# A change to a kernel

A Trainium2 kernel in raw Bass. Each change is traced through the code before it is run; then its result is given, and at the end why.

## The inputs

From the reference program:

~~~python
kernel_name = 'mk_prb_d2_jaxref_r4_1a1d88'
~~~

The reference program's inputs, by name, type and shape:

~~~text
L0_attn_x: float32 [8, 512, 256]
L0_attn_Wq: float32 [256, 256]
L0_attn_Wk: float32 [256, 256]
L0_attn_Wv: float32 [256, 256]
L0_attn_Wg: float32 [256, 256]
L0_attn_Wgt: float32 [256, 16]
L0_attn_Wo: float32 [256, 256]
L0_ffn_gate_w: float32 [256, 8]
L0_ffn_w1: float32 [8, 256, 128]
L0_ffn_w2: float32 [8, 128, 256]
L0_ffn_w3: float32 [8, 256, 128]
L1_attn_W_in: float32 [1024, 256]
L1_attn_conv_w: float32 [512, 1, 4]
L1_attn_conv_b: float32 [512]
L1_attn_W_x: float32 [33, 512]
L1_attn_W_dt: float32 [512, 1]
L1_attn_b_dt: float32 [512]
L1_attn_A_log: float32 [512, 16]
L1_attn_D_param: float32 [512]
L1_attn_W_out: float32 [256, 512]
L1_ffn_gamma_light: float32 [256]
L1_ffn_wq_light: float32 [256, 512]
L1_ffn_wkv_light: float32 [256, 1024]
L1_ffn_wo_light: float32 [512, 256]
L1_ffn_q_routing_token: float32 [256]
L1_ffn_kv_routing_token: float32 [256]
L1_ffn_gamma_heavy: float32 [256]
L1_ffn_wq_heavy: float32 [256, 512]
L1_ffn_wkv_heavy: float32 [1024, 256]
L1_ffn_wo_heavy: float32 [512, 256]
~~~

## The kernel

This version passes the check below. Parts that the changes do not touch are left out, as marked.

~~~python
from contextlib import ExitStack
import numpy as np
import concourse.bass as bass
from concourse import mybir
from concourse.alu_op_type import AluOpType as ALU
F32 = mybir.dt.float32
ACT = mybir.ActivationFunctionType
X_AXIS = mybir.AxisListType.X
P = 128
B, T, D = 8, 512, 256
NT = T // P
ND = D // P
H, HD, CH = 16, 16, 64
HG = 4
E, HID = 8, 128
EG = 2
DI, DS, CONV = 512, 16, 4
NB = DI // P
AH, DH = 8, 64
HIDA = AH * DH
NA = HIDA // P
NQ = 256
# ... lines 23 to 26 left out
class Own:
    def __init__(self, eng, sem):
        self.eng, self.sem, self.n = eng, sem, 0
    def __call__(self, ins):
        ins.then_inc(self.sem, 1)
        self.n += 1
        return self.n
    def need(self, n):
        self.eng.wait_ge(self.sem, n)
    def now(self, ins):
        self.need(self(ins))
# ... lines 38 to 47 left out
def layer0(nc, x, w, scr, PB, const, load_ln_exp):
    ctx = ExitStack()
    with ctx:
        def sb(name, shape):
            return ctx.enter_context(nc.sbuf_tensor(name, [P, *shape], F32))
        Wqk, Wvg, Wsm = sb("Wqk", [ND, 2 * D]), sb("Wvg", [ND, 2 * D]), sb("Wsm", [ND, H + E])
        Wo, W1, W3 = sb("Wo", [ND, D]), sb("W1", [ND, E, HID]), sb("W3", [ND, E, HID])
# ... lines 55 to 58 left out
        tri, bdmask, before = sb("tri", [CH]), sb("bdmask", [CH]), sb("before", [E, E])
        half = sb("half", [P])
        XI = sb("XI", [NT, D])
        X, XN, XT = sb("X", [NT, D]), sb("XN", [NT, D]), sb("XT", [ND, T])
# ... lines 63 to 74 left out
        S, kvm, sdec = sb("S", [2 * NT, D]), sb("kvm", [2, D]), sb("sdec", [D])
# ... lines 76 to 78 left out
        S2 = sb("S2", [NT])
# ... lines 80 to 85 left out
        over = {n: ctx.enter_context(nc.semaphore("a_" + n)) for n in ("x_in", "x1_st", "xn2_st", "s_st")}
        with nc.Block() as block:
            @block.sync
            def _(sp):
                loads = [
                    (Wqk[:, :, 0:D], w["L0_attn_Wq"].rearrange("(k p) n -> p k n", p=P)),
                    (Wqk[:, :, D:2 * D], w["L0_attn_Wk"].rearrange("(k p) n -> p k n", p=P)),
                    (Wvg[:, :, 0:D], w["L0_attn_Wv"].rearrange("(k p) n -> p k n", p=P)),
                    (Wvg[:, :, D:2 * D], w["L0_attn_Wg"].rearrange("(k p) n -> p k n", p=P)),
                    (Wsm[:, :, 0:H], w["L0_attn_Wgt"].rearrange("(k p) n -> p k n", p=P)),
                    (Wsm[:, :, H:H + E], w["L0_ffn_gate_w"].rearrange("(k p) n -> p k n", p=P)),
                    (Wo[:], w["L0_attn_Wo"].rearrange("(k p) n -> p k n", p=P)),
                    (W2[:], w["L0_ffn_w2"].rearrange("e p n -> p e n")),
                    (tok[:], w["L1_ffn_q_routing_token"].rearrange("(o d) -> o d", o=1).broadcast_to([P, D])),
                ]
                for k in range(ND):
                    for dst, name in ((W1, "L0_ffn_w1"), (W3, "L0_ffn_w3")):
                        loads.append((dst[:, k], w[name][:, k * P:(k + 1) * P, :].rearrange("e p n -> p e n")))
                sp.dma_start(XI[:], x[0].rearrange("(t p) d -> p t d", p=P)).then_inc(over["x_in"], 16)
                for dst, src in loads:
                    sp.dma_start(dst, src).then_inc(s["w_in"], 16)
                sp.wait_ge(s["w_in"], 16 * len(loads))
            @block.gpsimd
            def _(pool):
                own = Own(pool, s["own_g"])
                for t, v in ((Qp, 0.0), (Kp, 0.0), (suffix, 1.0), (prefix, 1.0), (chunk0, 1.0),
# ... lines 112 to 117 stand in the diff
                own.now(pool.affine_select(out=suffix[:], in_=suffix[:], compare_op=ALU.is_gt, fill=0.0, base=0,
                                       pattern=[[-1, P]], channel_multiplier=1))
                own.now(pool.affine_select(out=prefix[:], in_=prefix[:], compare_op=ALU.is_ge, fill=0.0, base=0,
                                       pattern=[[1, P]], channel_multiplier=-1))
                for c in range(2):
                    own.now(pool.affine_select(out=tri[c * CH:(c + 1) * CH], in_=tri[c * CH:(c + 1) * CH],
                                           compare_op=ALU.is_ge, fill=0.0, base=0,
                                           pattern=[[1, CH]], channel_multiplier=-1))
                for r in range(4):
                    q = bdmask[32 * r:32 * r + 32]
                    own.now(pool.memset(q, 0.0))
                    own.now(pool.memset(q[:, HD * r:HD * (r + 1)], 1.0))
                own.now(pool.affine_select(out=before[:], in_=before[:], compare_op=ALU.is_gt, fill=0.0, base=0,
                                       pattern=[[1, E], [-1, E]], channel_multiplier=0))
                own.now(pool.memset(suffix[CH:P, 0:CH], 0.0))
                own.now(pool.memset(prefix[0:CH, CH:P], 0.0))
        clear(nc, s)
        ident = const["ident"]
        with nc.Fori(0, B) as b:
          with nc.Block() as block:
            @block.sync
            def _(sp):
                def rows_of(name, t):
                    return scr[name][bass.ds(b, 1), t * P:(t + 1) * P, :].rearrange("o p d -> p (o d)")
                for t in range(NT):
                    if t == NT - 1:
                        sp.wait_ge(s["y_v"], EG * t + 1)
                        sp.dma_start(XI[:], x[bass.ds((b + 1) % B, 1), :, :].rearrange("o (t p) d -> p (o t) d", p=P)) \
                          .then_inc(over["x_in"], 16)
                    sp.wait_ge(s["x1_v"], t + 1)
                    sp.dma_start(rows_of("x1", t), X[:, t]).then_inc(over["x1_st"], 16)
                    sp.wait_ge(s["xn2_v"], t + 1)
                    sp.dma_start(rows_of("xn2", t), XN[:, t]).then_inc(over["xn2_st"], 16)
                sp.wait_ge(s["s_v"], NT)
                sp.dma_start(scr["s"][bass.ds(b, 1), :, :].rearrange("o p t -> p (o t)"), S2[:]) \
                  .then_inc(over["s_st"], 16)
            @block.gpsimd
            def _(pool):
                def power(out, base, after, value):
                    pool.wait_ge(s[after], value)
                    pool.tensor_tensor(out, base, half[:, 0:base.shape[1]], ALU.pow).then_inc(s["pow_g"], 1)
                def gates(t):
                    if t >= 2:
                        pool.wait_ge(s["arg_ps"], 2 * (t - 1))
                    pool.tensor_tensor(gU[:, t % 2], bc(gt[:, t], CH), mid(tri[:], H), ALU.mult) \
                        .then_inc(s["gU_g"], 1)
                def mask_decay(t):
                    pool.wait_ge(s["dec_raw"], 2 * (t + 1))
                    pool.tensor_tensor(dec[:, t], dec[:, t], mid(tri[:], H), ALU.mult).then_inc(s["dec_g"], 1)
                power(rstd[:], ve[:], "var", 1)
                pool.wait_ge(s["gt_v"], 1)
                gates(0)
                gates(1)
                gates(2)
                mask_decay(0)
                gates(3)
                power(rfac[:].rearrange("p t c -> p (t c)"), ssq[:].rearrange("p t c -> p (t c)"), "ssq_v", 1)
                for t in range(1, NT):
                    mask_decay(t)
                for t in range(NT):
                    power(hr[:, t], hs[:, t], "hs_v", t + 1)
                    power(rstd[:, t:t + 1], ve[:, t:t + 1], "var", t + 2)
            @block.tensor
            def _(pe):
                def mm(out, lhsT, rhs, start=True, stop=True):
                    return pe.matmul(out, lhsT, rhs, start=start, stop=stop)
# ... lines 184 to 247 left out
                def outer(t):
# ... lines 249 to 255 left out
                    for c in range(2 if t < NT - 1 else 1):
                        rows = slice(c * CH, (c + 1) * CH)
# ... lines 258 to 288 left out
                for t in range(NT):
# ... lines 290 to 293 left out
                    for c in range(2):
                        rows = slice(c * CH, (c + 1) * CH)
# ... lines 296 to 298 left out
                    for c in range(2):
                        rows, n = slice(c * CH, (c + 1) * CH), 2 * t + c
# ... lines 301 to 324 left out
            def _(act):
# ... lines 326 to 341 left out
                for t in range(NT):
# ... lines 343 to 345 left out
                    for i, dst in enumerate((Qp, Kp)):
                        src = PB[2 + t % 2][:, i * D:(i + 1) * D]
# ... lines 348 to 379 left out
                for t in range(NT):
# ... lines 381 to 387 left out
                    act.activation(OGT[:, :, t * P:(t + 1) * P], PB[0][:, 0:D].rearrange("p (k i) -> p k i", k=ND),
                                   ACT.Copy).then_inc(s["ogT_sb"], 1)
            @block.vector
            def _(dve):
                own = Own(dve, s["own_v"])
                def layernorm_stats(X, t0, t1):
                    for t in range(t0, t1):
                        own(dve.bn_stats(st[:, t], X[:, t]))
                    own.need(own.n)
                    for t in range(t0, t1):
                        own(dve.bn_aggr(mv[:, t], st[:, t]))
                    own.need(own.n)
                    dve.tensor_scalar(ve[:, t0:t1], mv[:, t0:t1, 1], LN_EPS, None, ALU.add).then_inc(s["var"], 1)
                def normalise(X, t):
                    return dve.tensor_scalar(XN[:, t], X[:, t], mv[:, t, 0:1], rstd[:, t:t + 1],
                                             ALU.subtract, ALU.mult)
# ... lines 404 to 410 stand in the diff
                dve.tensor_copy(XT[:, 1], PB[1][:]).then_inc(s["xT_sb"], 1)
                dve.wait_ge(s["sm_ps"], 1)
                dve.tensor_copy(SM[:].rearrange("p t h -> p (t h)"), PB[6][:, 0:NT * (H + E)]).then_inc(s["sm_tm"], 1)
                dve.wait_ge(s["sm_tm"], 1)
                dve.wait_ge(s["glog_a"], 1)
                own.now(dve.tensor_scalar(la[:], SM[:, :, 0:H], 0.0, None, ALU.min))
                own.now(dve.tensor_tensor(le[:], la[:], ll[:], ALU.subtract))
                dve.tensor_scalar(gt[:], le[:], 1.0 / 16.0, None, ALU.mult).then_inc(s["gt_v"], 1)
                own.now(dve.tensor_reduce(gm[:], SM[:, :, H:H + E], X_AXIS, ALU.max))
# ... lines 420 to 488 left out
                def hidden(n):
# ... lines 490 to 493 left out
                    for e in range(4):
                        q = dve.scalar_tensor_tensor(out=HH[:, n % 2, e], in0=PB[3][:, e * HID:(e + 1) * HID],
                                                     scalar=SC[:, t, 4 * g + e:4 * g + e + 1], in1=HS[:, n % 2, e],
                                                     op0=ALU.mult, op1=ALU.mult)
                    q.then_inc(s["h_v"], 1)
                def add_experts(n):
                    t = n // EG
# ... lines 501 to 514 stand in the diff
                dve.wait_ge(s["sc_v"], 1)
                decayed(0)
                state(0)
                for t in range(NT):
                    hidden(EG * t)
# ... lines 520 to 523 left out
                    own.now(dve.tensor_tensor(o, PB[0][:, D:2 * D].rearrange("p (h e) -> p h e", h=H),
                                              bc(ER[:, 1, t], HD), ALU.mult))
                    own.now(dve.tensor_tensor(O[:, t], O[:, t], PB[0][:, 0:D], ALU.add))
                    dve.tensor_scalar(O[:, t], O[:, t], fq[:, t:t + 1], None, ALU.mult).then_inc(s["o_v"], 1)
# ... lines 528 to 535 left out
                    dve.tensor_tensor(O[:, t], O[:, t], SG[:, t], ALU.mult).then_inc(s["og_v"], 1)
# ... lines 537 to 542 left out
                    dve.tensor_tensor(X[:, t], X[:, t], PB[0][:, D:2 * D], ALU.add).then_inc(s["x1_v"], 1)
                    if t < NT - 1:
                        state(t + 1)
                    dve.wait_ge(s["x1_v"], t + 1)
                    layernorm_stats(X, t, t + 1)
                next_input(NT - 1)
          clear(nc, s)
        with nc.Block() as block:
# ... lines 551 to 560 stand in the diff
        s0, es, mins, part = sb("s0", [B, NT]), sb("es", [B, NT]), sb("mins", [B, NT]), sb("part", [B])
        first, kinv, keys = sb("first", [B]), sb("kinv", [P]), sb("keys", [B, NT])
        rows = sb("rows", [P])
        s = {n: ctx.enter_context(nc.semaphore("r_" + n)) for n in
             "s_in const_g es_a mins_v part_v r_ps keys_v rows_ps rows_v stored".split()}
        with nc.Block() as block:
# ... lines 567 to 587 stand in the diff
                for i in range(1, ROUTE_ITERS):
                    pe.wait_ge(s["part_v"], i)
                    pe.matmul(PB[i % 2][:, 0:B], kinv[:], part[:], start=True, stop=True).then_inc(s["r_ps"], 1)
                pe.wait_ge(s["keys_v"], 1)
                pe.transpose(PB[2][0:B * NT, 0:P], keys[:].rearrange("p b t -> p (b t)"), const["ident"][:]) \
# ... lines 593 to 598 stand in the diff
                    if i > 1:
                        dve.wait_ge(s["r_ps"], i - 1)
                    r = first[:] if i == 1 else PB[(i - 1) % 2][:, 0:B]
                    if i == ROUTE_ITERS:
                        dve.tensor_tensor(keys[:], es[:], bc(r, NT), ALU.min).then_inc(s["keys_v"], 1)
                        break
                    dve.tensor_tensor(mins[:], es[:], bc(r, NT), ALU.min).then_inc(s["mins_v"], 1)
                    dve.wait_ge(s["mins_v"], i)
                    dve.tensor_reduce(part[:], mins[:], X_AXIS, ALU.add).then_inc(s["part_v"], 1)
                dve.wait_ge(s["rows_ps"], 1)
                dve.tensor_copy(rows[0:B * NT], PB[2][0:B * NT, 0:P]).then_inc(s["rows_v"], 1)
# ... lines 610 to 613 left out
def layer1(nc, out, w, scr, PB, const, load_ln_exp):
    SLOTS = 3
    NSC = DS * 2
    NQT = NQ // P
# ... lines 618 to 636 left out
    with ExitStack() as ctx:
        def sb(name, shape):
            return ctx.enter_context(nc.sbuf_tensor(name, [P, *shape], F32))
        Win, Wx, Wout = sb("Win", [ND, 2 * DI]), sb("Wx", [NB, 2 * DS + 1]), sb("Wout", [NB, D])
        cw, cb, Wdt, bdt, Dp = sb("cw", [NB, CONV]), sb("cb", [NB]), sb("Wdt", [NB]), sb("bdt", [NB]), sb("Dp", [NB])
        A = sb("A", [NB, DS])
        Wq, Wk, Wv = ([sb(f"W{n}{i}", [ND, HIDA]) for i in range(2)] for n in "qkv")
        Wo = [sb(f"Wao{i}", [NA, D]) for i in range(2)]
        gamma = sb("gamma", [2, ND])
        before = sb("before1", [T + 3 * P])
        half = sb("half1", [NT])
        X = sb("X1", [NT, D])
        XT, XRT = sb("XT1", [ND, T]), sb("XRT", [ND, T])
        XR = sb("XR", [NT, D])
        O, OT = XR[:, 0:2].rearrange("p t d -> p (t d)"), XR[:, 2:4].rearrange("p t d -> p (t d)")
        U, SZ, DEL, DU = (sb(n, [NB, T]) for n in ("U", "SZ", "DEL", "DU"))
# ... lines 653 to 660 left out
        Wxdt = sb("Wxdt", [NB, P])
        DA, HB2, HC = sb("DA", [2, 2, T]), sb("HB", [2, 2, T]), sb("HC", [3, 2, T])
        HB = [HB2[:, 0], HB2[:, 1], XT[:]]
        KR, KC = sb("KR", [T]), sb("KC", [NT])
        ahead, ties = sb("ahead", [NT]), sb("ties", [NT])
        numbers, SelT = sb("numbers", [NQ]), sb("SelT", [NQT, T])
        XG = KR[:].rearrange("p (k q) -> p k q", k=ND)
        ssq, fx = sb("ssq1", [NT]), sb("fx", [NT])
        Q = [sb("Qa0", [4, T]), sb("Qa1", [4, NQ])]
        K, V = ([sb(f"{n}{i}", [4, T]) for i in range(2)] for n in ("Ka", "Va"))
        XN = V[0][:, 0:2].rearrange("p a (c d) -> p (a c) d", d=D)
        act_junk, KJ = sb("act_junk", [2, D]), HC[:, 0]
# ... lines 673 to 754 stand in the diff
                sp.dma_start(scr["ssm"][:], SSM[0:2 * DS + 1]).then_inc(s["ssm_st"], 16)
                sp.wait_ge(s["ssm_st"], 16)
                for st in range(DS):
                    if st >= SLOTS:
                        sp.wait_ge(s["dbu_g"], 2 * (st - SLOTS + 1))
                        sp.wait_ge(s["hc_v"], 2 * (st - SLOTS + 1))
                    sp.dma_start(BC[:, st % SLOTS], scr["ssm"][1 + st:2 * DS + 1:DS, :].unsqueeze(0)
                                 .broadcast_to([P, 2, T])).then_inc(s[f"bc_in{st % SLOTS}"], 16)
                following = bass.ds((b + 1) % B, 1)
                sp.wait_ge(s["av_ps"], 2 * NT)
                sp.dma_start(XN, scr["xn2"][following, :, :].rearrange("o (t p) d -> p (o t) d", p=P)) \
                  .then_inc(over["xn_in"], 16)
                sp.wait_ge(s["pj_ps"], len(proj))
                sp.dma_start(KC[:], scr["key"][following, :, :].rearrange("o p t -> p (o t)")) \
                  .then_inc(over["key_in"], 16)
                sp.dma_start(KR[:], scr["keyrow"][following, :].broadcast_to([P, T])).then_inc(over["key_in"], 16)
                for t in range(NT):
                    sp.wait_ge(s["x_v"], t + 1)
                    sp.dma_start(out[bass.ds(b, 1), t * P:(t + 1) * P, :].rearrange("o p d -> p (o d)"), X[:, t]) \
                      .then_inc(over["out_st"], 16)
# ... lines 775 to 784 left out
            @block.gpsimd
            def _(pool):
                pool.memset(XP[:, :, 0:CONV - 1], 0.0).then_inc(s["pad_g"], 1)
                pool.wait_ge(s["ssq_v"], 1)
                pool.tensor_tensor(fx[:], ssq[:], half[:], ALU.pow).then_inc(s["pow_g"], 1)
                pool.wait_ge(s["rank_v"], 1)
                for t in range(NT):
                    pool.tensor_scalar(Sel[:, t], numbers[:], ahead[:, t:t + 1], None, ALU.is_equal) \
                        .then_inc(s["sel_g"], 1)
                for n in range(NSC + 2):
                    if n < NSC:
                        st, g = divmod(n, 2)
# ... lines 797 to 802 stand in the diff
                                           ALU.mult).then_inc(s["dbu_g"], 1)
                    if n == 2:
                        pool.wait_ge(s["skip_v"], NB)
                    if n >= 2 and not added_by_dve(n - 2):
                        add_state(pool, n - 2, "add_g")
            @block.tensor
            def _(pe):
                def mm(out, lhsT, rhs, start=True, stop=True):
                    return pe.matmul(out, lhsT, rhs, start=start, stop=stop)
                pe.wait_ge(over["xn_in"], 16 * (b + 1))
                for t in range(NT):
                    for k in range(ND):
# ... lines 815 to 821 stand in the diff
                            for k in range(ND):
# ... lines 823 to 833 stand in the diff
                q.then_inc(s["ssm_ps"], 1)
# ... lines 835 to 845 stand in the diff
                        if what == "v":
                            q = mm(PB[2 + i % 4][:], XRT[:, k, j * P:(j + 1) * P], Wv[kind][:, k], k == 0, k == ND - 1)
                        elif what == "q" and kind:
                            if j == 0:
                                pe.wait_ge(s["gather_a"], 1)
                            q = mm(PB[2 + i % 4][:, 0:NQ], Wq[1][:, k, j * P:(j + 1) * P], XG[:, k], k == 0, k == ND - 1)
                        else:
                            W = (Wq if what == "q" else Wk)[kind]
                            q = mm(PB[2 + i % 4][:], W[:, k, j * P:(j + 1) * P], XRT[:, k], k == 0, k == ND - 1)
# ... lines 855 to 860 stand in the diff
                            mm(PB[1][:, k * NQ:(k + 1) * NQ], XR[:, t, k * P:(k + 1) * P], Sel[:, t],
                               t == 0, t == NT - 1)
                    for j in range(NQT):
                        for t in range(NT):
                            q = pe.transpose(PB[6 + j][:, t * P:(t + 1) * P], Sel[:, t, j * P:(j + 1) * P], ident[:])
                    q.then_inc(s["gather_ps"], 1)
                def attend(q):
                    m = q
                    if m < ITEMS:
                        par, bank = m % 2, PB[3 + m % 3]
                        rows = slice(DH * par, DH * (par + 1))
# ... lines 872 to 957 left out
            def _(act):
                own = Own(act, s["own_a"])
                def project(i):
                    kind, what, j = projections[i]
                    act.wait_ge(s["pj_ps"], i + 1)
                    dst = {"q": Q, "k": K, "v": V}[what][kind]
                    act.activation(dst[:, j], PB[2 + i % 4][:, 0:dst.shape[2]], ACT.Copy,
                                   scale=DH ** -0.5 if what == "q" else 1.0) \
                        .then_inc(s["pj_a"], 1)
                act.wait_ge(over["xn_in"], 16 * (b + 1))
                for t in range(NT):
                    if t >= 2:
                        act.wait_ge(s["ssq_a"], t - 1)
                    act.activation(act_junk[:, t % 2], XN[:, t], ACT.Square, accum_out=ssq[:, t:t + 1]) \
                        .then_inc(s["ssq_a"], 1)
                act.wait_ge(s["xT_ps"], 1)
                act.activation(XT[:, 0], PB[0][:], ACT.Copy).then_inc(s["xT_sb"], 1)
                for k in range(NB):
                    act.wait_ge(s["in_ps"], k + 1)
                    act.activation(XP[:, k, CONV - 1:], PB[4 + k][:], ACT.Copy)
                    act.activation(DEL[:, k], PB[4 + k][:], ACT.Identity, bias=cb[:, k:k + 1],
                                   scale=cw[:, k, CONV - 1:CONV]).then_inc(s["in_a"], 1)
                act.wait_ge(s["xrT_ps"], 1)
                for k in range(ND):
                    act.activation(XRT[:, k], PB[2 + k][:], ACT.Copy).then_inc(s["xrT_sb"], 1)
# ... lines 983 to 992 stand in the diff
                for g in range(NB // 2):
                    act.wait_ge(s["z_v"], 2 * g + 2)
                    e = DEL[:, 2 * g:2 * g + 2]
# ... lines 996 to 1001 stand in the diff
                        act.wait_ge(s["del_v"], 2 * n + 2)
                    if n >= 2:
                        act.wait_ge(s["scan_v"], n - 1)
                    for j in range(2):
                        q = act.activation(DA[:, n % 2, j, 1:], DEL[:, 2 * g + j, 1:], ACT.Exp,
                                           scale=A[:, 2 * g + j, st:st + 1])
                    q.then_inc(s["dA_a"], 1)
                def attend(q):
# ... lines 1010 to 1026 left out
                    if 0 <= m < ITEMS:
# ... lines 1028 to 1030 left out
                        act.activation(PT[:, m % 2], PB[6 + m % 2][:], ACT.Copy).then_inc(s["pt_a"], 1)
                    if last_of_tile(q - 5):
                        act.wait_ge(s["ot_ps"], tile_of(q - 5) + 1)
                        act.activation(OT, PB[0][:], ACT.Copy).then_inc(s["ot_a"], 1)
                for what, i in plan:
                    if what == "proj":
                        project(i)
                    elif what == "gather":
                        act.wait_ge(s["gather_ps"], 1)
                        act.activation(XG, PB[1][:].rearrange("p (k q) -> p k q", k=ND), ACT.Copy) \
                           .then_inc(s["gather_a"], 1)
                        act.activation(SelT[:, 0], PB[6][:], ACT.Copy).then_inc(s["gather_a"], 1)
                    elif what == "att":
# ... lines 1044 to 1049 stand in the diff
                dve.wait_ge(s["xT_ps"], 1)
                dve.tensor_copy(XT[:, 1], PB[1][:]).then_inc(s["xT_sb"], 1)
                dve.wait_ge(s["ssq_a"], NT)
                dve.tensor_scalar(ssq[:], ssq[:], 1e-24, None, ALU.max).then_inc(s["ssq_v"], 1)
                dve.wait_ge(s["pow_g"], 1)
                dve.wait_ge(over["x_in"], 16 * (b + 1))
                dve.wait_ge(over["xn_in"], 16 * (b + 1))
                for t in range(NT):
                    dve.tensor_scalar(XR[:, t], XN[:, t], fx[:, t:t + 1], D ** 0.5, ALU.mult, ALU.mult) \
                        .then_inc(s["xr_v"], 1)
                dve.wait_ge(s["pad_g"], 1)
                for k in range(NB):
                    dve.wait_ge(s["in_a"], k + 1)
# ... lines 1063 to 1078 left out
                dve.tensor_tensor(ahead[:], ahead[:], ties[:], ALU.add).then_inc(s["rank_v"], 1)
                dve.wait_ge(s["dt_ps"], 1)
                for k in range(NB):
                    dve.tensor_scalar(DU[:, k], PB[0][:], Wdt[:, k:k + 1], bdt[:, k:k + 1], ALU.mult, ALU.add) \
                        .then_inc(s["z_v"], 1)
                for g in range(NB // 2):
                    dve.wait_ge(s["soft_a"], g + 1)
                    pair = slice(2 * g, 2 * g + 2)
                    dve.scalar_tensor_tensor(out=DEL[:, pair], in0=DU[:, pair], scalar=0.0, in1=DEL[:, pair],
                                             op0=ALU.max, op1=ALU.add).then_inc(s["del_v"], 2)
                    dve.wait_ge(s["del_v"], 2 * g + 2)
                    dve.tensor_tensor(DU[:, pair], DEL[:, pair], U[:, pair], ALU.mult).then_inc(s["du_v"], 2)
                dve.wait_ge(s["du_v"], NB)
                for k in range(NB):
                    dve.tensor_scalar(YA[:, k], U[:, k], Dp[:, k:k + 1], None, ALU.mult).then_inc(s["skip_v"], 1)
                dve.wait_ge(s["skip_v"], NB)
# ... lines 1095 to 1100 stand in the diff
                    dve.wait_ge(s["dA_a"], n + 1)
                    dve.wait_ge(s["dbu_g"], n + 1)
                    h = HB[n % 3].rearrange("p j t -> p (j t)")
                    dve.tensor_tensor_scan(h, DA[:, n % 2].rearrange("p j t -> p (j t)"), h, 0.0,
                                           ALU.mult, ALU.add).then_inc(s["scan_v"], 1)
# ... lines 1106 to 1146 left out
                for what, i in plan:
                    if what == "gather":
                        dve.wait_ge(s["gather_ps"], 1)
                        dve.tensor_copy(SelT[:, 1], PB[7][:]).then_inc(s["gather_v"], 1)
                    elif what == "att":
                        attend(i)
                    elif what == "scan":
                        if i < NSC:
                            scan(i)
                        if 0 <= i - 1 < NSC:
                            times_c(i - 1)
                        if 0 <= i - 2 < NSC and added_by_dve(i - 2):
                            add_state(dve, i - 2, "add_v")
                        if i == NSC + 1:
                            gate()
                for t in range(NT):
                    dve.wait_ge(s["y_ps"], t + 1)
                    dve.tensor_tensor(X[:, t], X[:, t], PB[OUT_BANKS[t]][:, 0:D], ALU.add).then_inc(s["x_v"], 1)
          clear(nc, s)
        with nc.Block() as block:
# ... lines 1167 to 1174 stand in the diff
        "x1": nc.dram_tensor("x1_scratch", [B, T, D], F32).ap(),
        "xn2": nc.dram_tensor("xn2_scratch", [B, T, D], F32).ap(),
        "s": nc.dram_tensor("s_scratch", [B, P, NT], F32).ap(),
        "key": nc.dram_tensor("key_scratch", [B, P, NT], F32).ap(),
        "keyrow": nc.dram_tensor("keyrow_scratch", [B, T], F32).ap(),
        "ssm": nc.dram_tensor("ssm_scratch", [2 * DS + 1, T], F32).ap(),
    }
    def load_ln_exp(act):
        act.add_instruction(mybir.InstLoadActFuncSet(name=nc.get_next_instruction_name(), act_func_set_id=LN_EXP_TABLE,
                                                     ins=[], outs=[]))
    with ExitStack() as ctx:
        PB = [ctx.enter_context(nc.psum_tensor(f"bank{i}", [P, 512], F32)) for i in range(8)]
        ident = ctx.enter_context(nc.sbuf_tensor("ident", [P, P], F32))
        made = ctx.enter_context(nc.semaphore("ident_made"))
        with nc.Block() as block:
            @block.gpsimd
            def _(pool):
                pool.memset(ident[:], 0.0).then_inc(made, 1)
                pool.wait_ge(made, 1)
                pool.affine_select(out=ident[:], in_=ident[:], compare_op=ALU.not_equal, fill=1.0, base=0,
                                   pattern=[[-1, P]], channel_multiplier=1).then_inc(made, 1)
                pool.wait_ge(made, 2)
        const = {"ident": ident}
# ... lines 1198 to 1223 left out
~~~

## The check

Each version is built for the chip and then run in the instruction-level simulator with its race detector on. The run must end, and the outputs must be finite and agree with the reference within bounds. A version can fail by a data race, a semaphore race, a deadlock, NaN or inf, wrong values, a read of memory that it has not written, or a refusal by the build. The simulator fills memory that was never written with NaN and refuses most reads of bytes that still belong to an earlier tile.

## Change 1, to the kernel above

~~~diff
--- before.py
+++ after.py
@@ -112,6 +112,9 @@
                              (chunk1, 0.0), (tri, 1.0), (bdmask, 1.0), (before, 1.0), (half, -0.5)):
                     own(pool.memset(t[:], v))
                 own(pool.memset(S[:, 0], 0.0))
+                for i, n in enumerate(("x1_st", "xn2_st", "s_st")):
+                    pool.memset(S2[:, i:i + 1], 0.0).then_inc(over[n], 1)
+                    pool.wait_ge(over[n], 1)
                 own.need(own.n)
                 own.now(pool.memset(chunk0[CH:P], 0.0))
                 own.now(pool.memset(chunk1[CH:P], 1.0))
@@ -404,7 +407,7 @@
                 dve.wait_ge(over["x_in"], 16 * (b + 1))
                 layernorm_stats(XI, 0, NT)
                 dve.wait_ge(s["pow_g"], 1)
-                dve.wait_ge(over["xn2_st"], 16 * NT * b)
+                dve.wait_ge(over["xn2_st"], 16 * NT * b + 1)
                 for t in range(NT):
                     normalise(XI, t).then_inc(s["xn_tm"], 1)
                 dve.wait_ge(s["xT_ps"], 1)
@@ -501,14 +504,14 @@
                     if n % EG:
                         dve.wait_ge(s["y_v"], n)
                     elif n == 0:
-                        dve.wait_ge(over["x1_st"], 16 * NT * b)
+                        dve.wait_ge(over["x1_st"], 16 * NT * b + 1)
                     dve.wait_ge(s["y_ps"], n + 1)
                     dve.tensor_tensor(X[:, t], (X if n % EG else XI)[:, t], PB[1][:, 0:D], ALU.add).then_inc(s["y_v"], 1)
                 def next_input(t):
                     dve.wait_ge(s["pow_g"], 4 + 2 * t)
                     normalise(X, t).then_inc(s["xn2_v"], 1)
                     if t == 0:
-                        dve.wait_ge(over["s_st"], 16 * b)
+                        dve.wait_ge(over["s_st"], 16 * b + 1)
                     dve.wait_ge(s["xn2_v"], t + 1)
                     dve.tensor_tensor_reduce(prod[:, t], XN[:, t], tok[:], 1.0, 0.0, ALU.mult, ALU.add,
                                              S2[:, t:t + 1]).then_inc(s["s_v"], 1)
@@ -551,10 +554,10 @@
             @block.sync
             def _(sp):
                 sp.wait_ge(over["x_in"], 16 * (B + 1))
-                sp.wait_ge(over["x1_st"], 16 * NT * B)
-                sp.wait_ge(over["xn2_st"], 16 * NT * B)
-                sp.wait_ge(over["s_st"], 16 * B)
-def routing(nc, scr, PB, const, load_weights):
+                sp.wait_ge(over["x1_st"], 16 * NT * B + 1)
+                sp.wait_ge(over["xn2_st"], 16 * NT * B + 1)
+                sp.wait_ge(over["s_st"], 16 * B + 1)
+def routing(nc, scr, PB, const, beside):
     with ExitStack() as ctx:
         def sb(name, shape):
             return ctx.enter_context(nc.sbuf_tensor(name, [P, *shape], F32))
@@ -567,21 +570,24 @@
             @block.sync
             def _(sp):
                 sp.dma_start(s0[:], scr["s"][:].rearrange("b p t -> p b t")).then_inc(s["s_in"], 16)
-                load_weights(sp)
+                beside["sync"](sp)
                 sp.wait_ge(s["keys_v"], 1)
                 sp.dma_start(scr["key"][:].rearrange("b p t -> p b t"), keys[:]).then_inc(s["stored"], 16)
                 sp.wait_ge(s["rows_v"], 1)
                 sp.dma_start(scr["keyrow"][:].rearrange("b (t p) -> (b t) p", p=P), rows[0:B * NT]) \
                   .then_inc(s["stored"], 16)
                 sp.wait_ge(s["stored"], 32)
+                beside["keys"](sp)
             @block.gpsimd
             def _(pool):
                 pool.memset(first[:], T / K_FETCH).then_inc(s["const_g"], 1)
                 pool.memset(kinv[:], 1.0 / K_FETCH).then_inc(s["const_g"], 1)
+                beside["gpsimd"](pool)
             @block.scalar
             def _(act):
                 act.wait_ge(s["s_in"], 16)
                 act.activation(es[:], s0[:], ACT.Exp).then_inc(s["es_a"], 1)
+                beside["scalar"](act)
             @block.tensor
             def _(pe):
                 pe.wait_ge(s["const_g"], 2)
@@ -593,6 +599,7 @@
                   .then_inc(s["rows_ps"], 1)
             @block.vector
             def _(dve):
+                beside["vector"](dve)
                 dve.wait_ge(s["es_a"], 1)
                 dve.wait_ge(s["const_g"], 2)
                 for i in range(1, ROUTE_ITERS + 1):
@@ -673,82 +680,86 @@
         YR = act_junk
         nmax, sums, rec = sb("nmax", [3, 4]), sb("sums", [TILES, AH]), sb("rec", [TILES, AH])
         names = """own_v own_a own_g xT_ps xT_sb ssq_a ssq_v pow_g xr_v xrT_ps xrT_sb
-            in_ps in_a conv_v u_a ssm_ps ssm_a ssm_st dt_ps z_v abs_a pad_g soft_a del_v du_v rank_v sel_g gather_ps gather_a gather_v
+            in_ps in_a sz_a conv_v u_a ssm_ps ssm_a ssm_st dt_ps z_v abs_a pad_g soft_a del_v du_v rank_v sel_g gather_ps gather_a gather_v
             bc_in0 bc_in1 bc_in2 dA_a dbu_g scan_v hc_v skip_v add_v add_g
             pj_ps pj_a s_ps max_v exp_a pt_ps pt_a av_ps on_v ot_ps ot_a yo_ps yo_v ym_v y_ps x_v"""
         s = {n: ctx.enter_context(nc.semaphore("b_" + n)) for n in names.split()}
-        over = {n: ctx.enter_context(nc.semaphore("b_" + n)) for n in ("w_in", "x_in", "xn_in", "key_in", "out_st")}
+        over = {n: ctx.enter_context(nc.semaphore("b_" + n)) for n in ("small_in", "w_in", "late_in", "x_in", "xn_in",
+                                                                       "key_in", "out_st")}
         def load_weights(sp):
             rows = "(k p) n -> p k n"
-            loads = [
-                (Win[:], w["L1_attn_W_in"].rearrange(rows, p=P)),
+            small = [
+                (A[:], w["L1_attn_A_log"].rearrange(rows, p=P)),
+                (gamma[:, 0], w["L1_ffn_gamma_light"]),
+                (gamma[:, 1], w["L1_ffn_gamma_heavy"]),
                 (Wx[:], w["L1_attn_W_x"].rearrange(rows, p=P)),
-                (Wout[:], w["L1_attn_W_out"].rearrange(rows, p=P)),
                 (cw[:], w["L1_attn_conv_w"].rearrange("(k p) o n -> p k (o n)", p=P)),
                 (cb[:], w["L1_attn_conv_b"]),
                 (Wdt[:], w["L1_attn_W_dt"]),
                 (bdt[:], w["L1_attn_b_dt"]),
                 (Dp[:], w["L1_attn_D_param"]),
-                (A[:], w["L1_attn_A_log"].rearrange(rows, p=P)),
+            ]
+            projected = [
                 (Wq[0][:], w["L1_ffn_wq_light"].rearrange(rows, p=P)),
                 (Wk[0][:], w["L1_ffn_wkv_light"][:, 0:HIDA].rearrange(rows, p=P)),
                 (Wv[0][:], w["L1_ffn_wkv_light"][:, HIDA:].rearrange(rows, p=P)),
-                (Wo[0][:], w["L1_ffn_wo_light"].rearrange(rows, p=P)),
                 (Wq[1][:], w["L1_ffn_wq_heavy"].rearrange(rows, p=P)),
-                (Wo[1][:], w["L1_ffn_wo_heavy"].rearrange(rows, p=P)),
-                (gamma[:, 0], w["L1_ffn_gamma_light"]),
-                (gamma[:, 1], w["L1_ffn_gamma_heavy"]),
             ]
             for k in range(ND):
                 kv = w["L1_ffn_wkv_heavy"][k * P:(k + 1) * P].rearrange("p (h c d) -> p h c d", c=2, d=DH)
                 for c, dst in enumerate((Wk[1], Wv[1])):
-                    loads.append((dst[:, k].rearrange("p (h d) -> p h d", d=DH), kv[:, :, c]))
-            for dst, src in loads:
-                sp.dma_start(dst, src).then_inc(over["w_in"], 16)
-            loaded.append(16 * len(loads))
-        loaded = []
-        routing(nc, scr, PB, const, load_weights)
-        with nc.Block() as block:
-            @block.sync
-            def _(sp):
-                sp.dma_start(XN, scr["xn2"][0].rearrange("(t p) d -> p t d", p=P)).then_inc(over["xn_in"], 16)
-                sp.dma_start(KC[:], scr["key"][0]).then_inc(over["key_in"], 16)
-                sp.dma_start(KR[:], scr["keyrow"][0:1, :].broadcast_to([P, T])).then_inc(over["key_in"], 16)
-                sp.wait_ge(over["w_in"], loaded[0])
-            @block.gpsimd
-            def _(pool):
-                own = Own(pool, s["own_g"])
-                own(pool.memset(half[:], -0.5))
-                own(pool.memset(DA[:], 0.0))
-                own.now(pool.memset(before[:], 1.0))
-                own.now(pool.affine_select(out=before[:], in_=before[:], compare_op=ALU.is_gt, fill=0.0,
-                                           base=3 * P, pattern=[[-1, T + 3 * P]], channel_multiplier=1))
-            @block.scalar
-            def _(act):
-                act.wait_ge(over["w_in"], loaded[0])
-                act.activation(A[:], A[:], ACT.Exp).then_inc(s["own_a"], 1)
-            @block.vector
-            def _(dve):
-                own = Own(dve, s["own_v"])
-                dve.wait_ge(over["w_in"], loaded[0])
-                dve.wait_ge(s["own_a"], 1)
-                own(dve.tensor_scalar(A[:], A[:], -1.0, None, ALU.mult))
-                own.now(dve.memset(numbers[:], 1.0))
-                own.now(dve.tensor_tensor_scan(numbers[:], numbers[:], numbers[:], -1.0, ALU.mult, ALU.add))
-                for k in range(NB):
-                    own(dve.tensor_copy(Wxdt[:, k], Wx[:, k, 0:1].broadcast_to([P, P])))
-                for i in range(2):
-                    for W in (Wq[i], Wk[i], Wv[i]):
-                        for k in range(ND):
-                            own(dve.tensor_scalar(W[:, k], W[:, k], gamma[:, i, k:k + 1], None, ALU.mult))
-                own.need(own.n)
+                    projected.append((dst[:, k].rearrange("p (h d) -> p h d", d=DH), kv[:, :, c]))
+            late = [
+                (Win[:], w["L1_attn_W_in"].rearrange(rows, p=P)),
+                (Wout[:], w["L1_attn_W_out"].rearrange(rows, p=P)),
+                (Wo[0][:], w["L1_ffn_wo_light"].rearrange(rows, p=P)),
+                (Wo[1][:], w["L1_ffn_wo_heavy"].rearrange(rows, p=P)),
+            ]
+            for loads, sem in ((small, "small_in"), (projected, "w_in"), (late, "late_in")):
+                for dst, src in loads:
+                    sp.dma_start(dst, src).then_inc(over[sem], 16)
+                loaded[sem] = 16 * len(loads)
+            sp.dma_start(XN, scr["xn2"][0].rearrange("(t p) d -> p t d", p=P)).then_inc(over["xn_in"], 16)
+        def load_keys(sp):
+            sp.dma_start(KC[:], scr["key"][0]).then_inc(over["key_in"], 16)
+            sp.dma_start(KR[:], scr["keyrow"][0:1, :].broadcast_to([P, T])).then_inc(over["key_in"], 16)
+            sp.wait_ge(over["late_in"], loaded["late_in"])
+        def set_constants(pool):
+            own = Own(pool, s["own_g"])
+            own(pool.memset(half[:], -0.5))
+            pool.memset(X[:, 0, 0:1], 0.0).then_inc(over["out_st"], 1)
+            pool.wait_ge(over["out_st"], 1)
+            own(pool.memset(DA[:], 0.0))
+            own.now(pool.memset(before[:], 1.0))
+            own.now(pool.affine_select(out=before[:], in_=before[:], compare_op=ALU.is_gt, fill=0.0,
+                                       base=3 * P, pattern=[[-1, T + 3 * P]], channel_multiplier=1))
+        def scale_weights(act):
+            own = Own(act, s["own_a"])
+            act.wait_ge(over["small_in"], loaded["small_in"])
+            own.now(act.activation(A[:], A[:], ACT.Exp))
+            own(act.activation(A[:], A[:], ACT.Copy, scale=-1.0))
+            for k in range(NB):
+                own(act.activation(Wxdt[:, k], Wx[:, k, 0:1].broadcast_to([P, P]), ACT.Copy))
+            act.wait_ge(over["w_in"], loaded["w_in"])
+            for i in range(2):
+                for W in (Wq[i], Wk[i], Wv[i]):
+                    for k in range(ND):
+                        own(act.activation(W[:, k], W[:, k], ACT.Copy, scale=gamma[:, i, k:k + 1]))
+            own.need(own.n)
+        def number(dve):
+            own = Own(dve, s["own_v"])
+            own.now(dve.memset(numbers[:], 1.0))
+            own.now(dve.tensor_tensor_scan(numbers[:], numbers[:], numbers[:], -1.0, ALU.mult, ALU.add))
+        loaded = {}
+        routing(nc, scr, PB, const, {"sync": load_weights, "keys": load_keys, "gpsimd": set_constants,
+                                     "scalar": scale_weights, "vector": number})
         clear(nc, s)
         ident = const["ident"]
         with nc.Fori(0, B) as b:
           with nc.Block() as block:
             @block.sync
             def _(sp):
-                sp.wait_ge(over["out_st"], 16 * NT * b)
+                sp.wait_ge(over["out_st"], 16 * NT * b + 1)
                 sp.dma_start(X[:], scr["x1"][bass.ds(b, 1), :, :].rearrange("o (t p) d -> p (o t) d", p=P)) \
                   .then_inc(over["x_in"], 16)
                 sp.wait_ge(s["ssm_a"], 1)
@@ -797,6 +808,8 @@
                         bc_loaded(pool, st)
                         if n < 2:
                             pool.wait_ge(s["du_v"], 2 * n + 2)
+                        if n == 2:
+                            pool.wait_ge(s["in_ps"], 2 * NB)
                         if n >= 3:
                             pool.wait_ge(s["hc_v"], n - 2)
                         pool.tensor_tensor(HB[n % 3], DU[:, 2 * g:2 * g + 2], mid(BC[:, st % SLOTS, 0], 2),
@@ -815,7 +828,13 @@
                         q = pe.transpose(PB[k][:, t * P:(t + 1) * P], XN[:, t, k * P:(k + 1) * P], ident[:])
                 q.then_inc(s["xT_ps"], 1)
                 pe.wait_ge(s["xT_sb"], 2)
-                for n in range(2 * NB):
+                def scan_in(n):
+                    if n >= NB:
+                        pe.wait_ge(s["in_a"], n - 3)
+                    for k in range(ND):
+                        q = mm(PB[4 + n % 4][:], Win[:, k, n * P:(n + 1) * P], XT[:, k], k == 0, k == ND - 1)
+                    q.then_inc(s["in_ps"], 1)
+                for n in range(NB + 2):
                     if n == NB:
                         for t in range(NT):
                             pe.wait_ge(s["xr_v"], t + 1)
@@ -823,11 +842,7 @@
                                 q = pe.transpose(PB[2 + k][:, t * P:(t + 1) * P], XR[:, t, k * P:(k + 1) * P],
                                                  ident[:])
                         q.then_inc(s["xrT_ps"], 1)
-                    if n >= NB:
-                        pe.wait_ge(s["in_a"], n - 3)
-                    for k in range(ND):
-                        q = mm(PB[4 + n % 4][:], Win[:, k, n * P:(n + 1) * P], XT[:, k], k == 0, k == ND - 1)
-                    q.then_inc(s["in_ps"], 1)
+                    scan_in(n)
                 for k in range(NB):
                     pe.wait_ge(s["u_a"], k + 1)
                     q = mm(PB[1][0:2 * DS + 1], Wx[:, k], U[:, k], k == 0, k == NB - 1)
@@ -835,11 +850,13 @@
                 for k in range(NB):
                     q = mm(PB[0][:], Wxdt[:, k], U[:, k], k == 0, k == NB - 1)
                 q.then_inc(s["dt_ps"], 1)
+                scan_in(NB + 2)
+                scan_in(NB + 3)
                 pe.wait_ge(s["xrT_sb"], 2)
                 def project(i):
                     kind, what, j = projections[i]
                     if i < 4:
-                        pe.wait_ge(s["in_a"], 2 * NB)
+                        pe.wait_ge(s["in_a"], NB + max(i - 1, 0))
                     else:
                         pe.wait_ge(s["pj_a"], i - 3)
                     for k in range(ND):
@@ -855,6 +872,7 @@
                     q.then_inc(s["pj_ps"], 1)
                 def gather():
                     pe.wait_ge(s["ssm_a"], 1)
+                    pe.wait_ge(s["in_a"], 2 * NB)
                     pe.wait_ge(s["sel_g"], NT)
                     for k in range(ND):
                         for t in range(NT):
@@ -983,10 +1001,12 @@
                 for k in range(NB):
                     act.wait_ge(s["conv_v"], k + 1)
                     act.activation(U[:, k], DEL[:, k], ACT.Silu).then_inc(s["u_a"], 1)
-                for k in range(NB):
+                load_ln_exp(act)
+                def gate_in(k):
                     act.wait_ge(s["in_ps"], NB + k + 1)
-                    act.activation(SZ[:, k], PB[4 + k][:], ACT.Silu).then_inc(s["in_a"], 1)
-                load_ln_exp(act)
+                    act.activation(SZ[:, k], PB[4 + k][:], ACT.Copy).then_inc(s["in_a"], 1)
+                gate_in(0)
+                gate_in(1)
                 act.wait_ge(s["ssm_ps"], 1)
                 act.activation(SSM[0:2 * DS + 1], PB[1][0:2 * DS + 1], ACT.Copy).then_inc(s["ssm_a"], 1)
                 act.wait_ge(s["u_a"], NB)
@@ -996,6 +1016,7 @@
                     own.now(act.activation(e, DU[:, 2 * g:2 * g + 2], ACT.Abs))
                     own.now(act.activation(e, e, ACT.Exp, scale=-1.0))
                     act.activation(e, e, ACT.Ln, bias=1.0).then_inc(s["soft_a"], 1)
+                    gate_in(2 + g)
                 def decay(n):
                     st, g = divmod(n, 2)
                     if n < 2:
@@ -1044,6 +1065,10 @@
                         attend(i)
                     elif i < NSC:
                         decay(i)
+                        if i == NSC - 1:
+                            act.wait_ge(s["in_a"], 2 * NB)
+                            act.activation(SZ[:], SZ[:], ACT.Silu).then_inc(s["sz_a"], 1)
+                            load_ln_exp(act)
             @block.vector
             def _(dve):
                 own = Own(dve, s["own_v"])
@@ -1095,6 +1120,7 @@
                 def gate():
                     dve.wait_ge(s["add_v"], adds(NSC, True))
                     dve.wait_ge(s["add_g"], adds(NSC, False))
+                    dve.wait_ge(s["sz_a"], 1)
                     for k in range(NB):
                         dve.tensor_tensor(DU[:, k], YA[:, k], SZ[:, k], ALU.mult).then_inc(s["ym_v"], 1)
                 def scan(n):
@@ -1167,8 +1193,9 @@
             @block.sync
             def _(sp):
                 sp.wait_ge(over["xn_in"], 16 * (B + 1))
+                sp.wait_ge(over["x_in"], 16 * B)
                 sp.wait_ge(over["key_in"], 32 * (B + 1))
-                sp.wait_ge(over["out_st"], 16 * NT * B)
+                sp.wait_ge(over["out_st"], 16 * NT * B + 1)
 def build(nc, out, w):
     x = w["L0_attn_x"]
     scr = {
~~~

### Trace

1. The diff, in order.
 - Layer0 init: Pool memsets `S2[:, 0..2]`, each adding 1 to `x1_st`, `xn2_st`, `s_st`; the DVE and final SP waits on these grow by 1.
 - `routing`: takes a dict `beside` of per-engine hooks.
 - Layer1 init: weight loads split over `small_in`, `w_in`, `late_in`; scaling moves from DVE to ACT; `XN` and key loads move into routing; `out_st` gets a +1 through `X[:, 0, 0:1]`.
 - Pool loop: wait `in_ps >= 2*NB` at n == 2.
 - PE: `scan_in(6)`, `scan_in(7)` move behind `dt_ps`; project waits are relaxed; gather gains an `in_a` wait.
 - ACT: SZ is copied raw by `gate_in`, Silu comes late with `sz_a`, the table load moves.
 - DVE: `gate()` waits `sz_a`. The end block adds an `x_in` wait.

2. Offset counts in layer0. Pool sets each of the three semaphores to 1 and waits for it, inside the init block. NT = 4, so `x1_st` is 1 at b=0, 65 at b=1, 449 at b=7 and 513 at the end; the waits ask 1, 65, 449, 513. `s_st` goes 1, 17, ..., 129 against `16 * b + 1` and `16 * B + 1`. Could a later store fill a wait before an earlier one lands? The stores of trip b follow `x1_v`, `xn2_v` and `s_v`, which DVE raises after its own wait, so the total is exact. The `S2` columns are 0 to 2 of 4, and DVE rewrites all four in a later block.

3. An engine +1 on a semaphore that DMAs raise by 16. The Trainium skill's DMA page says to dedicate a semaphore that is 0 at first DMA use and to wait for multiples of 16. This breaks that advice. Arithmetically the full count still means all data landed: 1 plus whole sixteens. The +1 is complete and waited for before the block ends, so it cannot be confused with a DMA part. Whether the build objects is not shown; a residual doubt remains.

4. Routing hooks. SP queues `s_in`, 9 small loads (A, two gammas, Wx, cw, cb, Wdt, bdt, Dp: 144), 8 projected loads (4 + 4: 128), 4 late (64), then XN. `loaded` is filled by the sync function, which is defined before the scalar one that reads it. XN is part of `V[0]`, which nothing touches in this block; `scr["xn2"]` was fully stored, since layer0's end waits for 513. `load_keys` comes after `stored >= 32`, so both key arrays have landed before they are read. Win, Wout and both Wo are waited by SP through `late_in`. XN and keys are covered by loop waits on `xn_in` and `key_in` and by the end counts `16 * (B + 1)` and `32 * (B + 1)`.

5. ACT scaling. It waits `small_in >= 144`, then Exp on A with `own.now` (1), Copy times -1 (2), four Wxdt copies (6), `w_in >= 128`, twelve scalings (18), and `need(18)`. gamma, A and Wx are all in the small set; Wq, Wk, Wv are all in the projected set, the heavy K and V halves included. The in-place write of A starts after its Exp has completed. `scale=gamma[:, i, k:k + 1]` is a [P,1] pointer, which the skill's ScalarE page lists for ACTIVATE; Identity already takes such operands here. ACT raises `es_a` before this work, so routing's chain is not held up. DVE's `number` uses only `own_v`. Pool's own count reaches 4, its last need. `X[:, 0, 0:1]` is complete through `out_st` before the loop's DMA into X.

6. PE against ACT, for a cycle. PE runs scan 0..3, xr transposes, scan 4 (`in_a >= 1`), 5 (`>= 2`), ssm, dt, scan 6 (`>= 3`), 7 (`>= 4`). ACT raises `in_a` 1..4 from XP/DEL, copies XRT, makes U, then `gate_in(0)` needs `in_ps` 5 and `gate_in(1)` needs 6, both issued before PE's `u_a` waits. Then come `ssm_ps`, and `z_v`, which needs `dt_ps`; `gate_in(2)` needs 7 and `gate_in(3)` 8, issued straight after dt without needing a gate. No cycle.

7. Banks. scan 6 and 7 use banks 6 and 7, last read by XP/DEL at `in_a` 3 and 4. Projects 0..3 use banks 2, 3, 4, 5 with thresholds 4, 4, 5, 6. Banks 2 and 3 are freed by `xrT_sb >= 2`; bank 4 is read by `gate_in(0)` (`in_a` 5) and bank 5 by `gate_in(1)` (6): exact. From i = 4, `pj_a` covers reuse.

8. Can banks 6 and 7 be overwritten before `gate_in(2)` and `gate_in(3)` read them? Gather now waits `in_a >= 8`. If light attention precedes gather, its PT transposes go to `PB[6 + m % 2]`; their PE waits are left out. Projections from i = 4 wait on `pj_a`, which ACT raises in the plan, after both gates, and ScalarE is strict FIFO by the skill. Attention needs projected operands that ACT copies as well, so the gates come first on the printed lines.

9. XT lives longer. `HB[2]` is XT, and scan 6 and 7 now read it late. Pool first writes `HB[2]` at n = 2 and now waits `in_ps >= 8`, the completion of scan 7; n = 5, 8, ... follow on the same queue. PE's scan 7 does not depend on Pool's n = 2, so this wait ends.

10. SZ. `gate_in` writes raw z; after `decay(31)` ACT waits `in_a >= 8`, applies Silu in place over 2048 elements, raises `sz_a`, and reloads the ln/exp set for later Exp. Before that the moved `load_ln_exp` precedes only Copies, Abs, Exp and Ln. `gate()` runs at i = 33 and waits `sz_a >= 1`; the plan reaches 31 on ACT without needing gate. `sz_a` is in `names`, so `clear` resets it. Any aliases of SZ in lines 653 to 660 are left out.

11. End counts. `x_in` gets 16 per trip, so `16 * B` = 128; `out_st` ends at 513. Both are reachable.

12. Weighing. Nothing followed to a failure. The riskiest new access is the late read of XT against Pool's `HB[2]`, closed by `pool.wait_ge(s["in_ps"], 2 * NB)`. The mixed +1 and the unseen attention waits leave some doubt. The forecast is that the version passes.

Verdict before the run: it passes the check (chance of passing: 80 in 100).

### Result

The version passed the check.

## Why change 1 passed

A near version failed with a data race:

~~~text
RaceCondition: Single-core race (core 0)
WRITE(XT1) without proper synchronization with prior op READ(XT1) which is PE instruction #4122, but this WRITE is only synchronized with PE instructions through #4120.
Prior Instruction I-2198 :  PE Matmult out=[dt.float32@bank7_set:[[512, 128], [1, 512]]] in=[dt.float32@XT1_set+512:[[1024, 128], [1, 512]], dt.float32@Win_set+1920:[[2048, 128], [1, 128]]] start_tensor_calc=False stop_tensor_calc=True tile_size=(128, 128) tile_position=(0, 0)  update:S[b_in_ps]++1
[cut]
~~~

From that version to this one:

~~~diff
--- before.py
+++ after.py
@@ -809,4 +809,6 @@
                         if n < 2:
                             pool.wait_ge(s["du_v"], 2 * n + 2)
+                        if n == 2:
+                            pool.wait_ge(s["in_ps"], 2 * NB)
                         if n >= 3:
                             pool.wait_ge(s["hc_v"], n - 2)
~~~

The tightest spot is `XT`, which is also the third scan buffer: `HB = [HB2[:, 0], HB2[:, 1], XT[:]]`. The change moves `scan_in(NB + 2)` and `scan_in(NB + 3)` behind the `dt_ps` matmuls. PE therefore still reads `XT[:, k]` while Pool may be starting its `tensor_tensor` into `HB[n % 3]`. At n = 2 that target is `XT`.

`pool.wait_ge(s["in_ps"], 2 * NB)` at n == 2 keeps it right. Each `scan_in` raises `in_ps` once, on its last matmul, so 8 means the eighth call has finished reading `XT`. Later writes at n = 5, 8 and so on follow that wait on Pool.

The near version differs only by lacking those two lines. Its message names a write of `XT1` against PE #4122, a matmul into bank 7 that reads `XT1_set+512` (k = 1) and `Win_set+1920` and updates `b_in_ps`. Offset 1920 is 1024 + 7 * 128, so it is the last matmul of `scan_in(7)`. The write was ordered only through #4120. The writer is not printed; it is likely Pool's n = 2 product.

The deciding rule, from the message, is that a write needs synchronization with the earlier read on another engine.

The trace in hindsight. The forecast was right. Step 9 decided it: the late `XT` reads against `HB[2]`, closed by the `in_ps` wait, which is the pair the near version's message points to. Step 8 leaned on attention waits that are left out, and step 10 on possible aliases of `SZ` in lines left out. The pass settles for the checker the doubt of step 3 about an engine's +1 on a DMA semaphore, and the bank 6 and 7 order of step 8. It settles neither for the chip.

To carry over. When matmuls are moved later, look up every other name of the buffer they read, and check that each writer under that name is ordered after the completion of the last moved read, as by a wait for its count.
